# A change to a kernel

A Trainium2 kernel in Tile. Each change is traced through the code before it is run; then its result is given, and at the end why.

## The inputs

From the reference program:

~~~python
kernel_name = 'mk_gnn_ffn_d2_gnn_r32_6ed72a'
~~~

The reference program's inputs, by name, type and shape:

~~~text
x: float32 [3125, 256]
src: int32 [50000]
dst: int32 [50000]
edge_attr_3: float32 [50000, 3]
edge_type_64: int32 [50000]
L0_gnn_query_emb: float32 [256]
L0_gnn_Wq: float32 [256, 256]
L0_gnn_bq: float32 [256]
L0_gnn_Wk: float32 [256, 256]
L0_gnn_bk: float32 [256]
L0_gnn_Wv: float32 [256, 256]
L0_gnn_bv: float32 [256]
L0_gnn_rel_w: float32 [64, 64]
L0_gnn_Wo: float32 [256, 256]
L0_gnn_bo: float32 [256]
L0_gnn_gamma: float32 [256]
L0_gnn_beta: float32 [256]
L0_ffn_attention_mask: float32 [8, 1, 1, 128]
L0_ffn_wr: float32 [256, 1]
L0_ffn_br: float32 [1]
L0_ffn_w1: float32 [256, 1024]
L0_ffn_b1: float32 [1024]
L0_ffn_w2: float32 [1024, 256]
L0_ffn_b2: float32 [256]
L1_gnn_lin_src_w0: float32 [64, 64]
L1_gnn_lin_src_w1: float32 [64, 64]
L1_gnn_lin_dst_w0: float32 [64, 64]
L1_gnn_lin_dst_w1: float32 [64, 64]
L1_gnn_tp1_w00: float32 [64, 64]
L1_gnn_tp1_w11: float32 [64, 64]
L1_gnn_tp1_w01: float32 [64, 64]
L1_gnn_tp1_w10: float32 [64, 64]
L1_gnn_tp2_w00: float32 [64, 64]
L1_gnn_tp2_w11: float32 [64, 64]
L1_gnn_tp2_w01: float32 [64, 64]
L1_gnn_tp2_w10: float32 [64, 64]
L1_gnn_lin_hidden_w0: float32 [64, 64]
L1_gnn_lin_hidden_w1: float32 [64, 64]
L1_gnn_lin_scalar_w: float32 [64, 64]
L1_ffn_Wr: float32 [256, 8]
L1_ffn_W1s: float32 [256, 1024]
L1_ffn_b1s: float32 [1024]
L1_ffn_W2s: float32 [1024, 256]
L1_ffn_b2s: float32 [256]
L1_ffn_W1p: float32 [8, 256, 1024]
L1_ffn_b1p: float32 [8, 1024]
L1_ffn_W2p: float32 [8, 1024, 256]
L1_ffn_b2p: float32 [8, 256]
~~~

## The kernel

This version passes the check below. Parts that the changes do not touch are left out, as marked.

~~~python
import math
from contextlib import ExitStack
import numpy as np
import concourse.bass as bass
import concourse.tile as tile
from concourse import mybir
F32 = mybir.dt.float32
F32R = mybir.dt.float32r
BF = mybir.dt.bfloat16
I32 = mybir.dt.int32
AF = mybir.ActivationFunctionType
OP = mybir.AluOpType
AX = mybir.AxisListType
PSUM = bass.MemoryType.PSUM
DRAM = bass.MemoryType.DRAM
N, D, E = 3125, 256, 50000
NT = (N + 127) // 128
NPAD = NT * 128
LAST = N - (NT - 1) * 128
NS = 392
NG = NS // 4
NB = 8
NBAT = (NG + NB - 1) // NB
BIG = 3.0e38
PADV = 1 << 20
EPS = 1e-5
NSL, NST = 32, 28
def dap(a, off, ap):
    return bass.AP(tensor=a.tensor, offset=a.offset + off, ap=ap)
class Kern:
    def __init__(self, tc, a, out):
        self.tc, self.nc, self.a, self.out = tc, tc.nc, a, out
    def pool(self, name, bufs=1, space=None, ctx=None, side=None):
# ... lines 34 to 39 stand in the diff
        c = self.cp = self.pool("consts")
        self.dp = self.pool("dram", space=DRAM)
        ji = c.tile([128, 128], I32, name="ji")
        nc.gpsimd.iota(ji, pattern=[[1, 128]], base=0, channel_multiplier=-1)
        self.idf = c.tile([128, 128], F32, name="idf")
        nc.vector.tensor_scalar(self.idf, ji, 0.0, None, op0=OP.is_equal)
        self.idb = c.tile([128, 128], BF, name="idb")
        nc.vector.tensor_copy(self.idb, self.idf)
        self.iof = c.tile([128, 128], F32, name="iof")
        nc.gpsimd.iota(self.iof, pattern=[[1, 128]], base=0, channel_multiplier=0,
                       allow_small_or_imprecise_dtypes=True)
        self.iop = c.tile([128, 1], F32, name="iop")
        nc.gpsimd.iota(self.iop, pattern=[[1, 1]], base=0, channel_multiplier=1,
                       allow_small_or_imprecise_dtypes=True)
# ... lines 54 to 59 left out
        self.ones = c.tile([128, 128], F32, name="ones")
        nc.vector.memset(self.ones, 1.0)
    def split(self, pool, src, shape, name, bufs=None, lo_engine=None):
        nc = self.nc
        kw = {} if bufs is None else {"bufs": bufs}
        hi = pool.tile(shape, F32R, name=name + "h", **kw)
        lo = pool.tile(shape, F32R, name=name + "l", **kw)
        nc.scalar.copy(hi, src)
        (lo_engine or nc.vector).tensor_tensor(lo, src, hi.bitcast(F32), op=OP.subtract)
        return hi, lo
    def mm3(self, out, lh, ll, rh, rl, start, stop):
        nc = self.nc
# ... lines 72 to 91 stand in the diff
                nc.scalar.activation(y[:, t, :], x[:, t, :], AF.Identity, bias=mb[:, i:i + 1], scale=rs[:, i:i + 1])
            else:
                nc.vector.tensor_scalar(y[:, t, :], x[:, t, :], rs[:, i:i + 1], mb[:, i:i + 1],
                                        op0=OP.mult, op1=OP.add)
    def meta(self):
        nc, a, dp = self.nc, self.a, self.dp
        cp = self.mp = self.pool("metac")
        src, dst, typ, att = a["src"], a["dst"], a["edge_type_64"], a["edge_attr_3"]
        self.srcT = cp.tile([128, NS], I32, name="srcT")
# ... lines 101 to 105 left out
        self.sh = cp.tile([128, NS, 3], F32, name="sh")
# ... lines 107 to 117 left out
            def rows(dest, ap, w, wid, base=0):
                for j in range(3):
                    lo = 1 if (base < 0 and j == 0) else 0
                    nc.sync.dma_start(dest[lo:128, j, 0:wid], dap(ap, w * (128 * (128 * j + lo) + base),
                                                                 [[128 * w, 128 - lo], [1, wid]]))
                if base < 0:
                    nc.sync.dma_start(dest[0:1, 0, w:wid], dap(ap, 0, [[wid, 1], [1, wid - w]]))
                nc.sync.dma_start(dest[0:6, 3, 0:wid], dap(ap, w * (128 * 384 + base), [[128 * w, 6], [1, wid]]))
                k = w * (E - 128 * 390 - base)
                nc.sync.dma_start(dest[6:7, 3, 0:k], dap(ap, w * (128 * 390 + base), [[k, 1], [1, k]]))
# ... lines 128 to 166 left out
            dg = p.tile([128, 4, 128], F32, name="dg")
# ... lines 168 to 176 left out
                    pt = ps.tile([128, 128], F32, name="pt", tag="ps")
# ... lines 178 to 210 left out
            po = ps.tile([128, NG], F32, name="po", tag="ps")
# ... lines 212 to 249 left out
        nc, a, cp, dp = self.nc, self.a, self.cp, self.dp
        self.qtab = dp.tile([NPAD + 128, 256], F32, name="qtab")
        self.kvtab = dp.tile([NPAD, 512], F32, name="kvtab")
        self.nfd = dp.tile([NPAD, 256], F32, name="nfd")
# ... lines 254 to 258 left out
            nf = p.tile([128, NT, 256], F32, name="nf0")
# ... lines 260 to 292 left out
                    pt = ps.tile([128, 2, 128], F32, name="pt")
# ... lines 294 to 302 left out
                    kv = w.tile([128, 512], F32, name="kv")
# ... lines 304 to 308 left out
    def gnn0(self):
        nc, a, tc = self.nc, self.a, self.tc
        self.agg0 = self.dp.tile([N + 128, 264], F32, name="agg0")
        PF = 3
        with ExitStack() as ctx:
# ... lines 314 to 335 left out
            DG, TY, QW, KV, OT, OY, QE, RE, SC, EX, US, CV, PN, OH = ({} for _ in range(14))
# ... lines 337 to 372 left out
                    SC[b] = w2.tile([128, 4, 32], F32, name="sc")
# ... lines 374 to 406 left out
            def msteps(b):
# ... lines 408 to 440 left out
                scan(ff, PN[b][:, 0], st, CV[b][:, 0:1], False)
                scan(fb, PN[b][:, 1], st, CV[b][:, 1:2], True)
                nc.vector.tensor_tensor(ff, ff, fb, op=OP.max)
                nc.vector.tensor_tensor(ff, st, ff, op=OP.subtract)
                nc.scalar.activation(fb, ff, AF.Exp)
                ex = mi[:, 128:256]
                nc.tensor.transpose(ex, fb, self.idf)
# ... lines 448 to 472 stand in the diff
                PA[g] = pa
            def evac(g):
                AB[g] = w2.tile([128, 260], F32, name="ab")
                nc.scalar.copy(AB[g], PA.pop(g))
            def comb(g):
                b, i = divmod(g, NB)
                pu = PU[g] = p1.tile([128, 260], F32, name="pu")
                nc.tensor.matmul(pu, lhsT=TG.pop(g), rhs=AB.pop(g), start=True, stop=True)
                if g and i:
                    nc.tensor.matmul(pu[0:1, :], lhsT=self.oc[:, g:g + 1], rhs=US[g - 1], start=False, stop=True,
                                     skip_group_check=True)
                elif g:
# ... lines 485 to 493 stand in the diff
                rv = nc.sync.value_load(self.bg[0:1, g:g + 1], min_val=0, max_val=N)
                nc.sync.dma_start(self.agg0[bass.ds(rv, 128), 0:260], US[g])
            AB, PA = {}, {}
# ... lines 497 to 499 left out
            def pump():
                if mq and next(mq[0], mq) is mq:
                    mq.pop(0)
# ... lines 503 to 539 left out
    def tile_rows(self, t):
        return LAST if t == NT - 1 else 128
    def ffn_weights(self, p, w1, w2, name, stage, bufs=None):
        nc = self.nc
        kw = {} if bufs is None else {"bufs": bufs}
        res = []
        for nm, src, shape, pat in (("1", w1, [128, 2, 1024], "(c p) f -> p c f"),
                                    ("2", w2, [128, 8, 256], "(c p) f -> p c f")):
            f = stage.tile(shape, F32, name=name + nm + "f", tag="stage")
            nc.sync.dma_start(f, src.rearrange(pat, p=128))
            hi = p.tile(shape, F32R, name=name + nm + "h", **kw)
            lo = p.tile(shape, F32R, name=name + nm + "l", **kw)
            nc.scalar.copy(hi, f)
            nc.vector.tensor_tensor(lo, f, hi.bitcast(F32), op=OP.subtract)
            if nm == "1":
                res.append([lambda c, s, t=t: t[:, c, s] for t in (hi, lo)])
            else:
                res.append([lambda f, t=t: t[:, f, :] for t in (hi, lo)])
        return res
    def xsplit(self, w, ps, tiles, name):
        nc = self.nc
        n = 128 * len(tiles)
        pt = ps.tile([128, 2, 256], F32, name="pt")
        for i, xt in enumerate(tiles):
            for c in range(2):
                nc.tensor.transpose(pt[:, c, 128 * i:128 * i + 128], xt[:, 128 * c:128 * c + 128], self.idf)
        hi = w.tile([128, 2, 256], F32R, name=name + "h")
        lo = w.tile([128, 2, 256], F32R, name=name + "l")
        nc.scalar.copy(hi[:, :, 0:n], pt[:, :, 0:n])
        nc.vector.tensor_tensor(lo[:, :, 0:n], pt[:, :, 0:n], hi[:, :, 0:n].bitcast(F32), op=OP.subtract)
        return hi, lo, n
    def ffn(self, w, ph, py, xh, xl, n, w1, w2, b1, act, emit, bias=None):
        nc = self.nc
        hs = []
        for f2 in range(4):
            p = ph.tile([128, 2, 256], F32, name="ph")
            for k in range(2):
                f = 2 * f2 + k
                for c in range(2):
                    s = slice(128 * f, 128 * f + 128)
                    self.mm3(p[:, k, 0:n], w1[0](c, s), w1[1](c, s), xh[:, c, 0:n], xl[:, c, 0:n],
                             c == 0, c == 1)
            h = w.tile([128, 2, 256], F32, name="h")
# ... lines 583 to 590 stand in the diff
        y = py.tile([128, 2, 256], F32, name="py")
        for i in range(n // 128):
            if bias is not None:
                nc.tensor.matmul(y[:, i, :], lhsT=bias[0][i], rhs=bias[1], start=True, stop=False)
            for f in range(8):
                s = slice(128 * i, 128 * i + 128)
                hh, hl = hs[f // 2]
                self.mm3(y[:, i, :], hh[:, f % 2, s], hl[:, f % 2, s], w2[0](f), w2[1](f),
                         f == 0 and bias is None, f == 7)
            emit(i, y[:, i, :])
    def bcast(self, p, ap, n, name, eng=None):
# ... lines 602 to 743 stand in the diff
        self.ru = gp.tile([128, 128], F32, name="ru")
# ... lines 745 to 826 stand in the diff
        PF = 3
        with ExitStack() as ctx:
            ftp = self.pool("g1ft", bufs=PF + 4, ctx=ctx)
            w2 = self.pool("g1w2", bufs=2, ctx=ctx)
            w3 = self.pool("g1w3", bufs=3, ctx=ctx)
            pp = self.pool("g1pp", bufs=1, space=PSUM, ctx=ctx)
            FT, XT, HT, EO, G3, OR, OC_, AB, TG, US, PA, PU = ({} for _ in range(12))
# ... lines 834 to 839 left out
            def dots(g):
                sh = self.sh[:, 4 * g:4 * g + 4, :, None].to_broadcast([128, 4, 3, 64])
# ... lines 842 to 863 left out
                nm = w3.tile([128, 4], F32, name="nm")
# ... lines 865 to 895 left out
                pa = PA[g] = pp.tile([128, 256], F32, name="pa")
# ... lines 897 to 915 left out
                pu = PU[g] = pp.tile([128, 256], F32, name="pu")
# ... lines 917 to 978 left out
            pt = ps.tile([128, 2, 256], F32, name="pt")
# ... lines 980 to 988 left out
                    f = stg.tile([128, 1024], F32, name="stg")
# ... lines 990 to 1006 left out
                    ag = w.tile([128, 256], F32, name="ag", bufs=3)
# ... lines 1008 to 1014 left out
                    pl = ps.tile([128, 2, 256], F32, name="py")
# ... lines 1016 to 1025 left out
            cd = p.tile([128, 8, NT], F32, name="cd")
# ... lines 1027 to 1056 left out
            tri = p.tile([128, 128], F32, name="tri")
            nc.vector.tensor_scalar(tri, self.iof, self.iop, None, op0=OP.is_gt)
            fl = lambda x: x.rearrange("p e t -> p (e t)")
            pr = ps.tile([128, 2, 256], F32, name="pt")
# ... lines 1061 to 1110 left out
                pm = ps.tile([128, 2, 256], F32, name="pt")
# ... lines 1112 to 1127 left out
                def emit(i, y):
                    nc.vector.tensor_copy(yt[:, i, :], y)
                    if i:
                        nc.scalar.dma_start(self.ybuf[256 * s:256 * s + 256].rearrange("(i p) d -> p i d", p=128), yt)
# ... lines 1132 to 1164 left out
        nv = nc.values_load(self.badi, min_val=0, max_val=1 << 20)
# ... lines 1166 to 1217 left out
    def general0(self):
        nc, a = self.nc, self.a
        def body(p, ps, off, n, gather, across, eq, old):
# ... lines 1221 to 1230 left out
            sc = p.tile([128, 4], F32, name="gsc")
# ... lines 1232 to 1236 left out
            for h in range(4):
                nc.vector.tensor_tensor(t, msk, across(sc[:, h:h + 1]), op=OP.add)
                nc.vector.tensor_reduce(mx[:, h:h + 1], t, axis=AX.X, op=OP.max)
            new = p.tile([128, 264], F32, name="gnew")
            nc.vector.tensor_tensor(new[:, 260:264], mx, old[:, 260:264], op=OP.max)
            s1 = p.tile([128, 4], F32, name="gs1")
            nc.vector.tensor_tensor(s1, old[:, 260:264], new[:, 260:264], op=OP.subtract)
# ... lines 1244 to 1258 stand in the diff
    def general1(self):
        nc, a = self.nc, self.a
        def body(p, ps, off, n, gather, across, eq, old):
            ft = p.tile([128, 576], F32, name="gft")
            gather(ft[:, 0:512], self.ftab, 0)
# ... lines 1264 to 1315 left out
            pa = ps.tile([128, 256], F32, name="gpa1")
# ... lines 1317 to 1320 left out
    def body(self):
        ET = mybir.EngineType
        tc = self.tc
        with ExitStack() as outer:
            self.ctx = outer
            self.consts()
            with ExitStack() as ctx:
                self.ctx = ctx
                self.meta()
                self.qkv()
                with tc.manual_schedule(engines={ET.SP, ET.Pool}):
                    self.gnn0()
# ... lines 1333 to 1339 stand in the diff
                self.general1()
            self.ctx = outer
            self.moe()
NAMES = ["x", "src", "dst", "edge_attr_3", "edge_type_64"] + ["L0_gnn_" + k for k in (
    "query_emb", "Wq", "bq", "Wk", "bk", "Wv", "bv", "rel_w", "Wo", "bo", "gamma", "beta")] + [
    "L0_ffn_" + k for k in ("wr", "br", "w1", "b1", "w2", "b2")] + ["L1_gnn_" + k for k in (
    "lin_src_w0", "lin_src_w1", "tp1_w00", "tp1_w11", "tp1_w01", "tp1_w10", "tp2_w00", "tp2_w11", "tp2_w01",
    "tp2_w10", "lin_hidden_w0", "lin_hidden_w1", "lin_scalar_w")] + ["L1_ffn_" + k for k in (
# ... lines 1348 to 1362 left out
~~~

## The check

Each version is built for the chip and then run in the instruction-level simulator with its race detector on. The run must end, and the outputs must be finite and agree with the reference within bounds. A version can fail by a data race, a semaphore race, a deadlock, NaN or inf, wrong values, a read of memory that it has not written, or a refusal by the build. The simulator fills memory that was never written with NaN and refuses most reads of bytes that still belong to an earlier tile. Tile gives a tile its slot at its first write; tiles of one tag take their slots in the order in which the code first writes them, while other ready work may be reordered; a deadlock over slots is found when the kernel is built.

## Change 1, to the kernel above

~~~diff
--- before.py
+++ after.py
@@ -34,6 +34,8 @@
         kw = {} if space is None else {"space": space}
         if side is not None:
             kw["side"] = side
+        if space != DRAM:
+            kw["reuse_waits"] = "tile"
         return (ctx or self.ctx).enter_context(self.tc.tile_pool(name=name, bufs=bufs, **kw))
     def consts(self):
         nc = self.nc
@@ -72,20 +74,37 @@
         nc.tensor.matmul(out, lhsT=lh, rhs=rh, start=start, stop=False)
         nc.tensor.matmul(out, lhsT=lh, rhs=rl, start=False, stop=False)
         nc.tensor.matmul(out, lhsT=ll, rhs=rh, start=False, stop=stop)
+    def rsqrt(self, pool, v, n, nm):
+        nc = self.nc
+        i = pool.tile([128, n], I32, name=nm + "ri")
+        nc.vector.tensor_scalar(i, v.bitcast(I32), 1, None, op0=OP.arith_shift_right)
+        nc.vector.tensor_scalar(i, i, -1.0, float(0x5F3759DF), op0=OP.mult, op1=OP.add)
+        y = i.bitcast(F32)
+        t = pool.tile([128, n], F32, name=nm + "rt")
+        for _ in range(3):
+            nc.vector.scalar_tensor_tensor(t, y, -0.5, y, op0=OP.mult, op1=OP.mult)
+            nc.vector.tensor_tensor(t, t, v, op=OP.mult)
+            nc.vector.scalar_tensor_tensor(y, t, 1.5, y, op0=OP.add, op1=OP.mult)
+        return y
+    def stats(self, pool, tiles, nm):
+        nc = self.nc
+        n = len(tiles)
+        mv = pool.tile([128, n, 2], F32, name=nm + "mv")
+        for i, x in enumerate(tiles):
+            st = pool.tile([128, 6], F32, name=nm + "st", bufs=4)
+            nc.vector.bn_stats(st, x)
+            nc.vector.bn_aggr(mv[:, i, :], st)
+        v = pool.tile([128, n], F32, name=nm + "v")
+        nc.vector.tensor_scalar(v, mv[:, :, 1], EPS, None, op0=OP.add)
+        return mv[:, :, 0], self.rsqrt(pool, v, n, nm)
+    def shift(self, pool, mean, rs, nm):
+        mb = pool.tile([128, mean.shape[-1]], F32, name=nm + "mb")
+        self.nc.vector.scalar_tensor_tensor(mb, mean, -1.0, rs, op0=OP.mult, op1=OP.mult)
+        return mb
     def layernorm(self, pool, x, y, t0, t1, nm):
         nc = self.nc
-        n = t1 - t0
-        mv = pool.tile([128, n, 2], F32, name=nm + "mv")
-        for t in range(t0, t1):
-            st = pool.tile([128, 6], F32, name=nm + "st", bufs=4)
-            nc.vector.bn_stats(st, x[:, t, :])
-            nc.vector.bn_aggr(mv[:, t - t0, :], st)
-        rs = pool.tile([128, n], F32, name=nm + "rs")
-        nc.vector.tensor_scalar(rs, mv[:, :, 1], EPS, None, op0=OP.add)
-        nc.scalar.activation(rs, rs, AF.Sqrt)
-        nc.vector.reciprocal(rs, rs)
-        mb = pool.tile([128, n], F32, name=nm + "mb")
-        nc.vector.scalar_tensor_tensor(mb, mv[:, :, 0], -1.0, rs, op0=OP.mult, op1=OP.mult)
+        mean, rs = self.stats(pool, [x[:, t, :] for t in range(t0, t1)], nm)
+        mb = self.shift(pool, mean, rs, nm)
         for t in range(t0, t1):
             i = t - t0
             if t % 2:
@@ -448,25 +467,22 @@
                 yield
                 EX[b] = w3.tile([128, 4, 32], F32, name="ex")
                 nc.scalar.copy(fl(EX[b]), ex)
-            VE, TG, PU = {}, {}, {}
+            TG, PU = {}, {}
             def vex(g, half):
                 b, i = divmod(g, NB)
                 if half == 0:
-                    VE[g] = w2.tile([128, 4, 4, 65], F32, name="ve")
-                    nc.vector.tensor_copy(VE[g][:, :, :, 64],
+                    nc.vector.tensor_copy(KV[g][:, :, 252:256],
                                           EX[b][:, :, 4 * i:4 * i + 4].rearrange("p h s -> p s h"))
-                ve = VE[g]
                 for s in (2 * half, 2 * half + 1):
                     for h in range(4):
-                        nc.scalar.activation(ve[:, s, h, 0:64], KV[g][:, s, 256 + 64 * h:320 + 64 * h], AF.Copy,
-                                             scale=EX[b][:, h, 4 * i + s:4 * i + s + 1])
+                        v = KV[g][:, s, 256 + 64 * h:320 + 64 * h]
+                        nc.scalar.activation(v, v, AF.Copy, scale=EX[b][:, h, 4 * i + s:4 * i + s + 1])
             def aggr(g):
                 b, i = divmod(g, NB)
-                ve = VE.pop(g)
                 pa = p1.tile([128, 260], F32, name="pa")
                 for s in range(4):
                     nc.tensor.matmul(pa[32 * s:32 * s + 32, :], lhsT=OH[b][:, 4 * i + s, :],
-                                     rhs=ve[:, s].rearrange("p h d -> p (h d)"), start=True, stop=True,
+                                     rhs=KV[g][:, s, 252:512], start=True, stop=True,
                                      tile_position=(0, 32 * s))
                 TG[g] = w3.tile([128, 128], F32, name="tg")
                 nc.vector.tensor_scalar(TG[g], self.iof, self.valc[:, g:g + 1], None, op0=OP.is_equal)
@@ -485,9 +501,9 @@
                     of = w2.tile([128, 4], F32, name="of")
                     nc.vector.tensor_scalar(of, CV[b][:, 2:6], self.oc[:, g:g + 1], None, op0=OP.mult)
                     for h in range(4):
-                        nc.tensor.matmul(pu[0:1, 65 * h:65 * h + 65], lhsT=of[:, h:h + 1],
-                                         rhs=US[g - 1][:, 65 * h:65 * h + 65], start=False, stop=True,
-                                         skip_group_check=True)
+                        for sl in (slice(h, h + 1), slice(4 + 64 * h, 68 + 64 * h)):
+                            nc.tensor.matmul(pu[0:1, sl], lhsT=of[:, h:h + 1], rhs=US[g - 1][:, sl], start=False,
+                                             stop=True, skip_group_check=True)
             def fin(g):
                 US[g] = w3.tile([128, 260], F32, name="us")
                 nc.scalar.copy(US[g], PU.pop(g))
@@ -583,8 +599,8 @@
             for k in range(2):
                 f = 2 * f2 + k
                 nc.scalar.activation(h[:, k, 0:n], p[:, k, 0:n], act, bias=b1[:, f:f + 1])
-            hh = w.tile([128, 2, 256], F32R, name="hh", bufs=6)
-            hl = w.tile([128, 2, 256], F32R, name="hl", bufs=6)
+            hh = w.tile([128, 2, 256], F32R, name="hh", bufs=5)
+            hl = w.tile([128, 2, 256], F32R, name="hl", bufs=5)
             nc.scalar.copy(hh[:, :, 0:n], h[:, :, 0:n])
             nc.vector.tensor_tensor(hl[:, :, 0:n], h[:, :, 0:n], hh[:, :, 0:n].bitcast(F32), op=OP.subtract)
             hs.append((hh, hl))
@@ -602,142 +618,206 @@
         t = p.tile([128, n], F32, name=name)
         (eng or self.nc.sync).dma_start(t, dap(ap, 0, [[0, 128], [1, n]]))
         return t
-    def colload(self, p, ap, k, name):
+    def colload(self, p, ap, k, name, eng=None):
         t = p.tile([128, k], F32, name=name)
-        self.nc.sync.dma_start(t, dap(ap, 0, [[1, 128], [128, k]]))
+        (eng or self.nc.sync).dma_start(t, dap(ap, 0, [[1, 128], [128, k]]))
         return t
     def mid(self):
         nc, a, cp, dp = self.nc, self.a, self.cp, self.dp
         KK = 1561
         x2 = self.x2
+        self.ftab = dp.tile([NPAD, 512], F32, name="ftab")
         with ExitStack() as ctx:
             p = self.pool("mid", ctx=ctx)
+            ps = self.pool("midp", bufs=2, space=PSUM, ctx=ctx)
+            with ExitStack() as c2:
+                stg = self.pool("mids", ctx=c2)
+                wof = stg.tile([128, 2, 256], F32, name="wof")
+                nc.sync.dma_start(wof, a["L0_gnn_Wo"].rearrange("(c p) f -> p c f", p=128))
+                woh, wol = self.split(p, wof, [128, 2, 256], "wo")
+                w1, w2 = self.ffn_weights(p, a["L0_ffn_w1"], a["L0_ffn_w2"], "f0", stg)
+                wxh, wxl = self.g1weights(p, stg, ps)
             w = self.pool("midw", bufs=2, ctx=ctx)
-            stg = self.pool("mids", ctx=ctx)
-            ps = self.pool("midp", bufs=2, space=PSUM, ctx=ctx)
-            wof = stg.tile([128, 2, 256], F32, name="wof", tag="stage")
-            nc.sync.dma_start(wof, a["L0_gnn_Wo"].rearrange("(c p) f -> p c f", p=128))
-            woh, wol = self.split(p, wof, [128, 2, 256], "wo")
-            w1, w2 = self.ffn_weights(p, a["L0_ffn_w1"], a["L0_ffn_w2"], "f0", stg)
-            b1 = self.colload(p, a["L0_ffn_b1"], 8, "b1")
-            b2 = self.bcast(p, a["L0_ffn_b2"], 256, "b2")
-            bo = self.bcast(p, a["L0_gnn_bo"], 256, "bo")
-            gam = self.bcast(p, a["L0_gnn_gamma"], 256, "gam")
-            bet = self.bcast(p, a["L0_gnn_beta"], 256, "bet")
-            wr = self.bcast(p, a["L0_ffn_wr"], 256, "wr")
-            br = self.bcast(p, a["L0_ffn_br"], 1, "br")
+            q = nc.scalar
+            b1 = self.colload(p, a["L0_ffn_b1"], 8, "b1", q)
+            b2 = self.bcast(p, a["L0_ffn_b2"], 256, "b2", q)
+            bo = self.bcast(p, a["L0_gnn_bo"], 256, "bo", q)
+            gam = self.bcast(p, a["L0_gnn_gamma"], 256, "gam", q)
+            bet = self.bcast(p, a["L0_gnn_beta"], 256, "bet", q)
+            wr = self.bcast(p, a["L0_ffn_wr"], 256, "wr", q)
+            br = self.bcast(p, a["L0_ffn_br"], 1, "br", q)
             xu = p.tile([128, NT, 256], F32, name="xu")
-            r = x2
             wv = p.tile([128, NT], F32, name="wv")
             CH = 5
-            for t0 in range(0, NT, CH):
-                for t in range(t0, t0 + CH):
-                    rows = self.tile_rows(t)
-                    ag = w.tile([128, 4, 65], F32, name="ag", bufs=3)
-                    v = w.tile([128, 256], F32, name="v", bufs=3)
-                    nf = w.tile([128, 256], F32, name="nf", bufs=3)
-                    if rows < 128:
-                        nc.gpsimd.memset(ag, 0.0)
-                    nc.sync.dma_start(ag[:rows].rearrange("p h d -> p (h d)"), self.agg0[128 * t:128 * t + rows, 0:260])
-                    nc.sync.dma_start(v, self.kvtab[128 * t:128 * t + 128, 256:512])
-                    nc.sync.dma_start(nf, self.nfd[128 * t:128 * t + 128, :])
-                    no = w.tile([128, 4], F32, name="no", bufs=3)
-                    rd = w.tile([128, 4], F32, name="rd", bufs=3)
-                    nc.vector.tensor_scalar(no, ag[:, :, 64], 0.0, None, op0=OP.is_equal)
-                    nc.vector.tensor_tensor(rd, ag[:, :, 64], no, op=OP.add)
-                    nc.vector.reciprocal(rd, rd)
-                    m = w.tile([128, 256], F32, name="m", bufs=3)
-                    nc.vector.tensor_tensor(m.rearrange("p (h d) -> p h d", h=4), ag[:, :, 0:64],
-                                            rd[:, :, None].to_broadcast([128, 4, 64]), op=OP.mult)
-                    nc.vector.scalar_tensor_tensor(m, v, no[:, 0:1], m, op0=OP.mult, op1=OP.add)
-                    mh, ml, _ = self.xsplit(w, ps, [m], "m")
-                    po = ps.tile([128, 2, 256], F32, name="po")
-                    for c in range(2):
-                        self.mm3(po[:, 0, :], mh[:, c, 0:128], ml[:, c, 0:128], woh[:, c, :], wol[:, c, :],
-                                 c == 0, c == 1)
-                    nc.gpsimd.tensor_tensor(nf, nf, bo, op=OP.add)
-                    nc.vector.tensor_tensor(r[:, t, :], po[:, 0, :], nf, op=OP.add)
-                self.layernorm(w, r, r, t0, t0 + CH, "lnr")
-                for t in range(t0, t0 + CH):
-                    rows = self.tile_rows(t)
-                    x = w.tile([128, 256], F32, name="xin", bufs=3)
-                    if rows < 128:
-                        nc.gpsimd.memset(x, 0.0)
-                    nc.sync.dma_start(x[:rows], a["x"][128 * t:128 * t + rows, :])
-                    nc.gpsimd.tensor_tensor(x, x, bet, op=OP.add)
-                    nc.vector.tensor_tensor(r[:, t, :], r[:, t, :], gam, op=OP.mult)
-                    nc.vector.tensor_tensor(r[:, t, :], r[:, t, :], x, op=OP.add)
-                self.layernorm(w, r, xu, t0, t0 + CH, "lnu")
-                for t in range(t0, t0 + CH):
+            def front(t0):
+                ld = {}
+                for n_ in ("ag", "v", "nf", "x"):
+                    ld[n_] = w.tile([128, CH, 260 if n_ == "ag" else 256], F32, name=n_,
+                                    bufs=1 if n_ in ("v", "nf") else 2)
+                rows = lambda ap: ap.rearrange("(t p) d -> p t d", p=128)
+                full = CH if t0 + CH < NT else CH - 1
+                r0, r1 = 128 * t0, 128 * (t0 + full)
+                for n_, ap in (("ag", self.agg0[:, 0:260]), ("x", a["x"])):
+                    if full < CH:
+                        nc.gpsimd.memset(ld[n_][:, full, :], 0.0)
+                        nc.sync.dma_start(ld[n_][:LAST, full, :], ap[r1:N])
+                    nc.sync.dma_start(ld[n_][:, 0:full, :], rows(ap[r0:r1]))
+                nc.sync.dma_start(ld["v"], rows(self.kvtab[r0:r0 + 128 * CH, 256:512]))
+                nc.sync.dma_start(ld["nf"], rows(self.nfd[r0:r0 + 128 * CH, :]))
+                den, m = ld["ag"][:, :, 0:4], ld["ag"][:, :, 4:260]
+                no = w.tile([128, CH, 4], F32, name="no")
+                rd = w.tile([128, CH, 4], F32, name="rd")
+                nc.vector.tensor_scalar(no, den, 0.0, None, op0=OP.is_equal)
+                nc.vector.tensor_tensor(rd, den, no, op=OP.add)
+                nc.vector.reciprocal(rd, rd)
+                for i in range(CH):
+                    nc.scalar.activation(ld["v"][:, i, :], ld["v"][:, i, :], AF.Copy, scale=no[:, i, 0:1])
+                m4 = m.rearrange("p t (h d) -> p t h d", h=4)
+                nc.vector.tensor_tensor(m4, m4, rd[:, :, :, None].to_broadcast([128, CH, 4, 64]), op=OP.mult)
+                nc.gpsimd.tensor_tensor(m, m, ld["v"], op=OP.add)
+                nc.gpsimd.tensor_tensor(ld["nf"], ld["nf"], bo[:, None, :].to_broadcast([128, CH, 256]), op=OP.add)
+                nc.gpsimd.tensor_tensor(ld["x"], ld["x"], bet[:, None, :].to_broadcast([128, CH, 256]), op=OP.add)
+                for i0 in range(0, CH, 2):
+                    k = min(2, CH - i0)
+                    mh, ml, _ = self.xsplit(w, ps, [m[:, i0 + j, :] for j in range(k)], "x")
+                    po = ps.tile([128, 2, 256], F32, name="po", bufs=1)
+                    for j in range(k):
+                        s = slice(128 * j, 128 * j + 128)
+                        for c in range(2):
+                            self.mm3(po[:, j, :], mh[:, c, s], ml[:, c, s], woh[:, c, :], wol[:, c, :],
+                                     c == 0, c == 1)
+                    nc.vector.tensor_tensor(x2[:, t0 + i0:t0 + i0 + k, :], po[:, 0:k, :], ld["nf"][:, i0:i0 + k, :],
+                                            op=OP.add)
+                T = range(t0, t0 + CH)
+                mean, rs = self.stats(w, [x2[:, t, :] for t in T], "s1")
+                nm = w.tile([128, CH], F32, name="nm")
+                nc.vector.tensor_scalar(nm, mean, -1.0, None, op0=OP.mult)
+                for i, t in enumerate(T):
+                    nc.vector.scalar_tensor_tensor(x2[:, t, :], x2[:, t, :], nm[:, i:i + 1], gam,
+                                                   op0=OP.add, op1=OP.mult)
+                    nc.vector.scalar_tensor_tensor(x2[:, t, :], x2[:, t, :], rs[:, i:i + 1], ld["x"][:, i, :],
+                                                   op0=OP.mult, op1=OP.add)
+                mean, rs = self.stats(w, [x2[:, t, :] for t in T], "s2")
+                mb = self.shift(w, mean, rs, "s2")
+                for i, t in enumerate(T):
+                    nc.scalar.activation(xu[:, t, :], x2[:, t, :], AF.Identity, bias=mb[:, i:i + 1],
+                                         scale=rs[:, i:i + 1])
                     j = w.tile([128, 256], F32, name="junk")
                     nc.vector.scalar_tensor_tensor(j, xu[:, t, :], 1.0, wr, op0=OP.mult, op1=OP.mult,
                                                    accum_out=wv[:, t:t + 1])
-            nc.vector.tensor_scalar(wv, wv, br, None, op0=OP.add)
-            wk = p.tile([128, NT], F32, name="wk")
-            pad = p.tile([128, 1], F32, name="pad")
-            nc.vector.tensor_scalar(pad, self.iop, LAST - 0.5, -BIG, op0=OP.is_gt, op1=OP.mult)
-            nc.vector.tensor_copy(wk, wv)
-            nc.vector.tensor_tensor(wk[:, NT - 1:NT], wk[:, NT - 1:NT], pad, op=OP.add)
-            wb = p.tile([128, NT, 128], F32, name="wb")
-            for t0 in range(0, NT, 4):
-                n = min(4, NT - t0)
-                pt = ps.tile([128, 4, 128], F32, name="pt")
-                for k in range(n):
-                    nc.tensor.transpose(pt[:, k, :], wk[:, t0 + k:t0 + k + 1].to_broadcast([128, 128]), self.idf)
-                nc.scalar.copy(wb[:, t0:t0 + n, :], pt[:, 0:n, :])
-            cnt = p.tile([128, NT], F32, name="cnt")
-            for t in range(NT):
-                j = w.tile([128, NT * 128], BF, name="junkb", bufs=1)
-                nc.vector.tensor_scalar(j, wb.rearrange("p t q -> p (t q)"), wk[:, t:t + 1], 0.0, op0=OP.is_gt,
-                                        op1=OP.add, accum_out=cnt[:, t:t + 1])
-            cand = p.tile([128, NT], F32, name="cand")
-            nc.vector.tensor_scalar(cand, cnt, KK - 0.5, None, op0=OP.is_lt)
-            cc = p.tile([128, NT], F32, name="cc")
-            nc.vector.tensor_scalar(cc, cnt, 1.0, None, op0=OP.add)
-            nc.vector.tensor_tensor(cc, cc, cand, op=OP.mult)
-            c1 = p.tile([128, 1], F32, name="c1")
-            nc.vector.tensor_reduce(c1, cc, axis=AX.X, op=OP.max)
-            pt = ps.tile([128, 4, 128], F32, name="pt")
-            nc.tensor.transpose(pt[:, 0, :], c1.to_broadcast([128, 128]), self.idf)
-            am = p.tile([128, 1], F32, name="am")
-            nc.vector.tensor_reduce(am, pt[:, 0, :], axis=AX.X, op=OP.max)
-            eq = p.tile([128, NT], F32, name="eq")
-            nc.vector.tensor_scalar(eq, cc, am, None, op0=OP.is_equal)
-            tri = p.tile([128, 128], F32, name="tri")
-            nc.vector.tensor_scalar(tri, self.iof, self.iop, None, op0=OP.is_gt)
-            pp = ps.tile([128, 4, 128], F32, name="pt")
-            nc.tensor.matmul(pp[:, 0, 0:NT], lhsT=tri, rhs=eq, start=True, stop=True)
-            nc.tensor.matmul(pp[:, 1, 0:NT], lhsT=self.ones, rhs=eq, start=True, stop=True)
-            ex = p.tile([128, NT + 1], F32, name="exs")
-            zz = p.tile([128, NT], F32, name="zz")
-            nc.vector.memset(ex, 0.0)
-            nc.vector.memset(zz, 1.0)
-            nc.vector.tensor_tensor_scan(ex[:, 1:], zz, pp[:, 1, 0:NT], 0.0, op0=OP.mult, op1=OP.add)
-            pos = p.tile([128, NT], F32, name="pos")
-            nc.vector.tensor_tensor(pos, pp[:, 0, 0:NT], ex[:, 0:NT], op=OP.add)
-            lim = p.tile([128, 1], F32, name="lim")
-            nc.vector.tensor_scalar(lim, am, -1.0, KK + 1.0 - 0.5, op0=OP.mult, op1=OP.add)
-            nc.vector.tensor_scalar(pos, pos, lim, None, op0=OP.is_lt)
-            nc.vector.tensor_tensor(pos, pos, eq, op=OP.mult)
-            sel = p.tile([128, NT], F32, name="sel")
-            nc.vector.tensor_scalar(sel, cc, am, None, op0=OP.is_lt)
-            nc.vector.tensor_tensor(sel, sel, cand, op=OP.mult)
-            nc.vector.tensor_tensor(sel, sel, pos, op=OP.add)
-            nc.vector.tensor_tensor(sel, sel, wv, op=OP.mult)
-            for t0 in range(0, NT, 2):
+                    nc.gpsimd.tensor_tensor(x2[:, t, :], x2[:, t, :], xu[:, t, :], op=OP.add)
+            def ffn0(t0):
                 ts = [t for t in (t0, t0 + 1) if t < NT]
-                xh, xl, n = self.xsplit(w, ps, [xu[:, t, :] for t in ts], "m")
-                def emit(i, y, ts=ts):
-                    t = ts[i]
-                    yb = w.tile([128, 256], F32, name="yb")
-                    nc.vector.tensor_tensor(yb, y, b2, op=OP.add)
-                    nc.gpsimd.tensor_tensor(xu[:, t, :], xu[:, t, :], x2[:, t, :], op=OP.add)
-                    nc.vector.scalar_tensor_tensor(x2[:, t, :], yb, sel[:, t:t + 1], xu[:, t, :],
+                xh, xl, n = self.xsplit(w, ps, [xu[:, t, :] for t in ts], "x")
+                def emit(i, y):
+                    nc.vector.tensor_tensor(xu[:, ts[i], :], y, b2, op=OP.add)
+                self.ffn(w, ps, ps, xh, xl, n, w1, w2, b1, AF.Gelu_apprx_tanh, emit)
+            def topk():
+                nc.vector.tensor_scalar(wv, wv, br, None, op0=OP.add)
+                wk = p.tile([128, NT], F32, name="wk")
+                pad = p.tile([128, 1], F32, name="pad")
+                nc.vector.tensor_scalar(pad, self.iop, LAST - 0.5, -BIG, op0=OP.is_gt, op1=OP.mult)
+                nc.vector.tensor_copy(wk, wv)
+                nc.vector.tensor_tensor(wk[:, NT - 1:NT], wk[:, NT - 1:NT], pad, op=OP.add)
+                wb = p.tile([128, NT, 128], F32, name="wb")
+                for t0 in range(0, NT, 4):
+                    n = min(4, NT - t0)
+                    pt = ps.tile([128, 4, 128], F32, name="pt")
+                    for k in range(n):
+                        nc.tensor.transpose(pt[:, k, :], wk[:, t0 + k:t0 + k + 1].to_broadcast([128, 128]), self.idf)
+                    nc.scalar.copy(wb[:, t0:t0 + n, :], pt[:, 0:n, :])
+                pi = p.tile([128, 1], I32, name="tpi")
+                nc.vector.tensor_copy(pi, self.iop)
+                pre = p.tile([128, 1], I32, name="tpre")
+                nc.vector.memset(pre, 0)
+                cd = p.tile([128, 1], I32, name="tcd")
+                tm = p.tile([128, 1], I32, name="ttm")
+                ct = p.tile([128, 1], F32, name="tct")
+                dg = p.tile([128, 1], I32, name="tdg")
+                junk = p.tile([128, NT * 128], BF, name="junkb")
+                def to_float(o, key):
+                    nc.vector.tensor_scalar(o, key, 31, None, op0=OP.arith_shift_right)
+                    nc.vector.tensor_scalar(o, o, 0, None, op0=OP.bitwise_not)
+                    nc.vector.tensor_scalar(o, o, -2147483648, None, op0=OP.bitwise_or)
+                    nc.vector.tensor_tensor(o, o, key, op=OP.bitwise_xor)
+                for sh, dig in ((25, 128), (18, 128), (11, 128), (4, 128), (0, 16)):
+                    nc.vector.tensor_scalar(cd, pi, sh, None, op0=OP.logical_shift_left)
+                    nc.vector.tensor_tensor(cd, cd, pre, op=OP.bitwise_or)
+                    to_float(tm, cd)
+                    nc.vector.memset(tm[0:1, :], 0)
+                    nc.vector.tensor_scalar(junk, wb.rearrange("p t q -> p (t q)"), tm.bitcast(F32), 0.0, op0=OP.is_ge,
+                                            op1=OP.add, accum_out=ct)
+                    nc.vector.tensor_scalar(ct, ct, KK - 0.5, None, op0=OP.is_gt)
+                    nc.vector.memset(ct[0:1, :], 0.0)
+                    pt = ps.tile([128, 4, 128], F32, name="pt")
+                    nc.tensor.matmul(pt[:, 0, 0:1], lhsT=self.ones[0:dig, :], rhs=ct[0:dig, :], start=True, stop=True)
+                    nc.vector.tensor_copy(dg, pt[:, 0, 0:1])
+                    nc.vector.tensor_scalar(dg, dg, sh, None, op0=OP.logical_shift_left)
+                    nc.vector.tensor_tensor(pre, pre, dg, op=OP.bitwise_or)
+                to_float(tm, pre)
+                thr = tm.bitcast(F32)
+                eq = p.tile([128, NT], F32, name="eq")
+                nc.vector.tensor_scalar(eq, wk, thr, None, op0=OP.is_equal)
+                sel = p.tile([128, NT], F32, name="sel")
+                ngt = p.tile([128, 1], F32, name="ngt")
+                nc.vector.tensor_scalar(sel, wk, thr, 0.0, op0=OP.is_gt, op1=OP.add, accum_out=ngt)
+                tri = p.tile([128, 128], F32, name="tri")
+                nc.vector.tensor_scalar(tri, self.iof, self.iop, None, op0=OP.is_gt)
+                pp = ps.tile([128, 4, 128], F32, name="pt")
+                nc.tensor.matmul(pp[:, 0, 0:NT], lhsT=tri, rhs=eq, start=True, stop=True)
+                nc.tensor.matmul(pp[:, 1, 0:NT], lhsT=self.ones, rhs=eq, start=True, stop=True)
+                nc.tensor.matmul(pp[:, 2, 0:1], lhsT=self.ones, rhs=ngt, start=True, stop=True)
+                ex = p.tile([128, NT + 1], F32, name="exs")
+                nc.vector.memset(ex, 0.0)
+                nc.vector.tensor_tensor_scan(ex[:, 1:], self.ones[:, 0:NT], pp[:, 1, 0:NT], 0.0,
+                                             op0=OP.mult, op1=OP.add)
+                pos = p.tile([128, NT], F32, name="pos")
+                nc.vector.tensor_tensor(pos, pp[:, 0, 0:NT], ex[:, 0:NT], op=OP.add)
+                nc.vector.tensor_scalar(pos, pos, pp[:, 2, 0:1], KK - 0.5, op0=OP.add, op1=OP.is_lt)
+                nc.vector.tensor_tensor(pos, pos, eq, op=OP.mult)
+                nc.vector.tensor_tensor(sel, sel, pos, op=OP.add)
+                nc.vector.tensor_tensor(sel, sel, wv, op=OP.mult)
+                return sel
+            def back(T, sel):
+                for t in T:
+                    nc.vector.scalar_tensor_tensor(x2[:, t, :], xu[:, t, :], sel[:, t:t + 1], x2[:, t, :],
                                                    op0=OP.mult, op1=OP.add)
-                self.ffn(w, ps, ps, xh, xl, n, w1, w2, b1, AF.Gelu_apprx_tanh, emit)
-    def g1prep(self):
+                mean, rs = self.stats(w, [x2[:, t, :] for t in T], "s3")
+                mb = self.shift(w, mean, rs, "s3")
+                for i, t in enumerate(T):
+                    f = xu[:, t, :]
+                    nc.scalar.activation(f, x2[:, t, :], AF.Identity, bias=mb[:, i:i + 1], scale=rs[:, i:i + 1])
+                    nc.gpsimd.tensor_tensor(x2[:, t, :], x2[:, t, :], f, op=OP.add)
+                fh, fl, _ = self.xsplit(w, ps, [xu[:, t, :] for t in T], "x")
+                po = ps.tile([128, 2, 256], F32, name="po", bufs=1)
+                row = w.tile([128, 2, 512], F32, name="row")
+                for i, t in enumerate(T):
+                    s = slice(128 * i, 128 * i + 128)
+                    for c in range(2):
+                        self.mm3(po[:, i, :], fh[:, c, s], fl[:, c, s], wxh[:, c, :], wxl[:, c, :], c == 0, c == 1)
+                    nc.gpsimd.tensor_copy(row[:, i, 0:192].rearrange("p (m u) -> p m u", m=3),
+                                          xu[:, t, 64:256].rearrange("p (u m) -> p m u", m=3))
+                    nc.gpsimd.tensor_copy(row[:, i, 448:512], xu[:, t, 0:64])
+                k = len(T)
+                nc.scalar.copy(row[:, 0:k, 192:448], po[:, 0:k, :])
+                nc.sync.dma_start(self.ftab[128 * T[0]:128 * (T[0] + k)].rearrange("(t p) d -> p t d", p=128),
+                                  row[:, 0:k, :])
+            order = []
+            nf0 = 0
+            for c in range(NT // CH):
+                front(CH * c)
+                while c < NT // CH - 1 and 2 * nf0 + 2 <= CH * (c + 1):
+                    ffn0(2 * nf0)
+                    nf0 += 1
+            sel = topk()
+            NB2 = (NT + 1) // 2
+            done = 0
+            for i in range(nf0, NB2):
+                ffn0(2 * i)
+            for i in range(NB2):
+                back([t for t in (2 * i, 2 * i + 1) if t < NT], sel)
+    def g1weights(self, keep, p, ps):
         nc, a, dp = self.nc, self.a, self.dp
-        self.ftab = dp.tile([NPAD, 512], F32, name="ftab")
         gp = self.mp
         self.wab = gp.tile([128, 128], F32, name="wab")
         self.lsc = gp.tile([128, 64], F32, name="lsc")
@@ -745,82 +825,61 @@
         wxd = dp.tile([256, 256], F32, name="wxd")
         im, it, s3 = 1.0 / 8.0, 1.0 / math.sqrt(128.0), 1.0 / math.sqrt(3.0)
         c1 = im * im * it
-        x2 = self.x2
-        with ExitStack() as ctx:
-            p = self.pool("g1s", ctx=ctx)
-            w = self.pool("g1sw", bufs=2, ctx=ctx)
-            ps = self.pool("g1sp", bufs=2, space=PSUM, ctx=ctx)
-            M = {}
-            for n_ in ("lin_src_w0", "lin_src_w1", "tp1_w00", "tp1_w11", "tp1_w01", "tp1_w10", "tp2_w00", "tp2_w11",
-                       "tp2_w01", "tp2_w10", "lin_hidden_w0", "lin_hidden_w1"):
-                M[n_] = p.tile([64, 64], F32, name=n_)
-                nc.sync.dma_start(M[n_], a["L1_gnn_" + n_])
-            for k in range(2):
-                nc.sync.dma_start(self.lsc[64 * k:64 * k + 64, :], a["L1_gnn_lin_scalar_w"])
-            nc.vector.tensor_scalar(self.lsc[0:64], self.lsc[0:64], im, None, op0=OP.mult)
-            nc.vector.tensor_scalar(self.lsc[64:128], self.lsc[64:128], 0.01, -im, op0=OP.mult, op1=OP.mult)
-            def prod(lhsT, rhs, name, scale, out=None):
-                m, n = lhsT.shape[-1], rhs.shape[-1]
-                q = ps.tile([128, 128], F32, name="q")
-                nc.tensor.matmul(q[:m, :n], lhsT=lhsT, rhs=rhs, start=True, stop=True)
-                t = p.tile([m, n], F32, name=name) if out is None else out
-                nc.vector.tensor_scalar(t, q[:m, :n], scale, None, op0=OP.mult)
-                return t
-            def tr(x, name):
-                q = ps.tile([128, 128], F32, name="q")
-                nc.tensor.transpose(q[:64, :64], x, self.idf[0:64, 0:64])
-                t = p.tile([64, 64], F32, name=name)
-                nc.vector.tensor_copy(t, q[:64, :64])
-                return t
-            l0, l1 = tr(M["lin_src_w0"], "l0t"), tr(M["lin_src_w1"], "l1t")
-            zab = p.tile([64, 128], F32, name="zab")
-            prod(M["tp1_w00"], l0, "", c1, zab[:, 0:64])
-            prod(M["tp1_w11"], l1, "", c1 * s3, zab[:, 64:128])
-            prod(zab, M["lin_hidden_w0"], "", 1.0, self.wab[:, 0:64])
-            nc.vector.tensor_scalar(self.wab[:, 64:128], self.wab[:, 0:64], -1.0, None, op0=OP.mult)
-            wabT = prod(M["lin_hidden_w0"], zab, "wabT", 1.0)
-            zc = prod(M["tp1_w01"], l0, "zc", c1)
-            zd = prod(M["tp1_w10"], l1, "zd", c1)
-            wcT = p.tile([64, 128], F32, name="wcT")
-            nc.vector.memset(wcT, 0.0)
-            prod(M["lin_hidden_w1"], zc, "", 1.0, wcT[:, 0:64])
-            wdT = p.tile([64, 128], F32, name="wdT")
-            nc.vector.memset(wdT, 0.0)
-            prod(M["lin_hidden_w1"], zd, "", 1.0, wdT[:, 64:128])
-            t11 = p.tile([64, 64], F32, name="t11")
-            nc.vector.tensor_scalar(t11, M["tp2_w11"], s3, None, op0=OP.mult)
-            for o_, l2, r1, r2 in ((0, wdT, M["tp2_w00"], t11), (64, wcT, M["tp2_w01"], M["tp2_w10"])):
-                q = ps.tile([128, 128], F32, name="q")
-                nc.tensor.matmul(q[:, 0:64], lhsT=wabT, rhs=r1, start=True, stop=False)
-                nc.tensor.matmul(q[:, 0:64], lhsT=l2, rhs=r2, start=False, stop=True)
-                nc.vector.tensor_scalar(self.ru[:, o_:o_ + 64], q[:, 0:64], it, None, op0=OP.mult)
-            r2 = prod(wcT[:, 0:64], t11, "r2", it)
-            u3 = prod(wdT[:, 64:128], M["tp2_w10"], "u3", it)
-            z = p.tile([128, 512], F32, name="zz")
-            nc.gpsimd.memset(z, 0.0)
-            nc.sync.dma_start(wxd.rearrange("(c p) f -> p c f", p=128), z.rearrange("p (c f) -> p c f", c=2))
-            nc.sync.dma_start(wxd[0:64, 192:256], r2)
-            for m in range(3):
-                nc.sync.dma_start(dap(wxd, (64 + m) * 256 + 64 * m, [[768, 64], [1, 64]]), u3)
-            wx = p.tile([128, 2, 256], F32, name="wx")
-            nc.sync.dma_start(wx, wxd.rearrange("(c p) f -> p c f", p=128))
-            wxh, wxl = self.split(p, wx, [128, 2, 256], "wx")
-            CH = 5
-            f = p.tile([128, NT, 256], F32, name="f")
-            for t0 in range(0, NT, CH):
-                self.layernorm(w, x2, f, t0, t0 + CH, "ln2")
-                for t in range(t0, t0 + CH):
-                    fh, fl, _ = self.xsplit(w, ps, [f[:, t, :]], "f")
-                    q = ps.tile([128, 256], F32, name="qx")
-                    for c in range(2):
-                        self.mm3(q, fh[:, c, 0:128], fl[:, c, 0:128], wxh[:, c, :], wxl[:, c, :], c == 0, c == 1)
-                    row = w.tile([128, 512], F32, name="row")
-                    nc.gpsimd.tensor_copy(row[:, 0:192].rearrange("p (m u) -> p m u", m=3),
-                                          f[:, t, 64:256].rearrange("p (u m) -> p m u", m=3))
-                    nc.scalar.copy(row[:, 192:448], q)
-                    nc.gpsimd.tensor_copy(row[:, 448:512], f[:, t, 0:64])
-                    nc.sync.dma_start(self.ftab[128 * t:128 * t + 128, :], row)
-                    nc.gpsimd.tensor_tensor(x2[:, t, :], x2[:, t, :], f[:, t, :], op=OP.add)
+        M = {}
+        for n_ in ("lin_src_w0", "lin_src_w1", "tp1_w00", "tp1_w11", "tp1_w01", "tp1_w10", "tp2_w00", "tp2_w11",
+                   "tp2_w01", "tp2_w10", "lin_hidden_w0", "lin_hidden_w1"):
+            M[n_] = p.tile([64, 64], F32, name=n_)
+            nc.sync.dma_start(M[n_], a["L1_gnn_" + n_])
+        for k in range(2):
+            nc.sync.dma_start(self.lsc[64 * k:64 * k + 64, :], a["L1_gnn_lin_scalar_w"])
+        nc.vector.tensor_scalar(self.lsc[0:64], self.lsc[0:64], im, None, op0=OP.mult)
+        nc.vector.tensor_scalar(self.lsc[64:128], self.lsc[64:128], 0.01, -im, op0=OP.mult, op1=OP.mult)
+        def prod(lhsT, rhs, name, scale, out=None):
+            m, n = lhsT.shape[-1], rhs.shape[-1]
+            q = ps.tile([128, 128], F32, name="po", bufs=1)
+            nc.tensor.matmul(q[:m, :n], lhsT=lhsT, rhs=rhs, start=True, stop=True)
+            t = p.tile([m, n], F32, name=name) if out is None else out
+            nc.vector.tensor_scalar(t, q[:m, :n], scale, None, op0=OP.mult)
+            return t
+        def tr(x, name):
+            q = ps.tile([128, 128], F32, name="po", bufs=1)
+            nc.tensor.transpose(q[:64, :64], x, self.idf[0:64, 0:64])
+            t = p.tile([64, 64], F32, name=name)
+            nc.vector.tensor_copy(t, q[:64, :64])
+            return t
+        l0, l1 = tr(M["lin_src_w0"], "l0t"), tr(M["lin_src_w1"], "l1t")
+        zab = p.tile([64, 128], F32, name="zab")
+        prod(M["tp1_w00"], l0, "", c1, zab[:, 0:64])
+        prod(M["tp1_w11"], l1, "", c1 * s3, zab[:, 64:128])
+        prod(zab, M["lin_hidden_w0"], "", 1.0, self.wab[:, 0:64])
+        nc.vector.tensor_scalar(self.wab[:, 64:128], self.wab[:, 0:64], -1.0, None, op0=OP.mult)
+        wabT = prod(M["lin_hidden_w0"], zab, "wabT", 1.0)
+        zc = prod(M["tp1_w01"], l0, "zc", c1)
+        zd = prod(M["tp1_w10"], l1, "zd", c1)
+        wcT = p.tile([64, 128], F32, name="wcT")
+        nc.vector.memset(wcT, 0.0)
+        prod(M["lin_hidden_w1"], zc, "", 1.0, wcT[:, 0:64])
+        wdT = p.tile([64, 128], F32, name="wdT")
+        nc.vector.memset(wdT, 0.0)
+        prod(M["lin_hidden_w1"], zd, "", 1.0, wdT[:, 64:128])
+        t11 = p.tile([64, 64], F32, name="t11")
+        nc.vector.tensor_scalar(t11, M["tp2_w11"], s3, None, op0=OP.mult)
+        for o_, l2, r1, r2 in ((0, wdT, M["tp2_w00"], t11), (64, wcT, M["tp2_w01"], M["tp2_w10"])):
+            q = ps.tile([128, 128], F32, name="po", bufs=1)
+            nc.tensor.matmul(q[:, 0:64], lhsT=wabT, rhs=r1, start=True, stop=False)
+            nc.tensor.matmul(q[:, 0:64], lhsT=l2, rhs=r2, start=False, stop=True)
+            nc.vector.tensor_scalar(self.ru[:, o_:o_ + 64], q[:, 0:64], it, None, op0=OP.mult)
+        r2 = prod(wcT[:, 0:64], t11, "r2", it)
+        u3 = prod(wdT[:, 64:128], M["tp2_w10"], "u3", it)
+        z = p.tile([128, 512], F32, name="zz")
+        nc.gpsimd.memset(z, 0.0)
+        nc.sync.dma_start(wxd.rearrange("(c p) f -> p c f", p=128), z.rearrange("p (c f) -> p c f", c=2))
+        nc.sync.dma_start(wxd[0:64, 192:256], r2)
+        for m in range(3):
+            nc.sync.dma_start(dap(wxd, (64 + m) * 256 + 64 * m, [[768, 64], [1, 64]]), u3)
+        wx = p.tile([128, 2, 256], F32, name="wx")
+        nc.sync.dma_start(wx, wxd.rearrange("(c p) f -> p c f", p=128))
+        return self.split(keep, wx, [128, 2, 256], "wx")
     def gnn1(self):
         nc, a, tc = self.nc, self.a, self.tc
         self.agg1 = self.dp.tile([N + 128, 256], F32, name="agg1")
@@ -1244,15 +1303,15 @@
             nc.scalar.activation(s1, s1, AF.Exp)
             nc.vector.tensor_tensor(sc, sc, new[:, 260:264], op=OP.subtract)
             nc.scalar.activation(sc, sc, AF.Exp)
-            ve = p.tile([128, 4, 65], F32, name="gve")
-            nc.vector.tensor_tensor(ve[:, :, 0:64], kv[:, 256:512].rearrange("p (h d) -> p h d", h=4),
+            v4 = lambda x: x.rearrange("p (h d) -> p h d", h=4)
+            nc.vector.tensor_tensor(v4(kv[:, 256:512]), v4(kv[:, 256:512]),
                                     sc[:, :, None].to_broadcast([128, 4, 64]), op=OP.mult)
-            nc.vector.tensor_copy(ve[:, :, 64], sc)
+            nc.vector.tensor_copy(kv[:, 252:256], sc)
             pa = ps.tile([128, 260], F32, name="gpa")
-            nc.tensor.matmul(pa, lhsT=eq, rhs=ve.rearrange("p h d -> p (h d)"), start=True, stop=True)
-            nv = new[:, 0:260].rearrange("p (h d) -> p h d", h=4)
-            nc.vector.tensor_tensor(nv, old[:, 0:260].rearrange("p (h d) -> p h d", h=4),
-                                    s1[:, :, None].to_broadcast([128, 4, 65]), op=OP.mult)
+            nc.tensor.matmul(pa, lhsT=eq, rhs=kv[:, 252:512], start=True, stop=True)
+            nc.vector.tensor_tensor(new[:, 0:4], old[:, 0:4], s1, op=OP.mult)
+            nc.vector.tensor_tensor(v4(new[:, 4:260]), v4(old[:, 4:260]),
+                                    s1[:, :, None].to_broadcast([128, 4, 64]), op=OP.mult)
             nc.vector.tensor_tensor(new[:, 0:260], new[:, 0:260], pa, op=OP.add)
             return new
         self.general(264, body)
@@ -1333,7 +1392,6 @@
                 self.general0()
                 self.x2 = self.pool("xp", ctx=outer, side="right").tile([128, NT, 256], F32, name="x2")
                 self.mid()
-                self.g1prep()
                 self.zfill()
                 with tc.manual_schedule(engines={ET.SP, ET.Pool}):
                     self.gnn1()
~~~

### Trace

1. Inventory, in diff order.
 - `pool`: every non-DRAM pool gets `reuse_waits="tile"`.
 - `rsqrt`, `stats`, `shift`: new; tags `nm`+`ri/rt/mv/st/v/mb`. `layernorm` calls them.
 - `vex`, `aggr`: tile `ve` goes; `KV[g]` columns 252:512 are the matmul operand.
 - `comb`: carry slices follow the order [4 denominators][256 values].
 - `ffn`: `hh`, `hl` go from 6 slots to 5.
 - `mid`: weights staged in a pool that closes; chunked `front`, `ffn0`, radix `topk`, `back`; `po` has one bank.
 - `g1weights`: the old `g1prep` weight algebra, in `mids` and tag `po`.
 - `general0`: the same column order. `body`: `g1prep` call removed.

2. `reuse_waits`: what the keyword does in the builder is not printed. Nothing printed shows an ordering being dropped.

3. `rsqrt`: `i` = bits of v shifted right by 1, then `-1.0*i + 0x5F3759DF`. For v = 1 this is 1597463007 − 532676608 = 1064786399, positive and below 2^31. The Trainium skill states that vector arithmetic is fp32 inside, so the seed is rounded by some tens of units, which Newton absorbs. Each trip forms t = −0.5·y·y·v, then y = (t+1.5)·y; three trips reach fp32 precision. v is at least EPS, so no zero enters. `y` is a view of `i`, written before it is read. Closed.

4. `vex`: does overwriting K columns 252:256 destroy input that is still needed? The copied value is `EX[b]`, the exponential of batch b's scores, so batch b's products have consumed K already. `tensor_copy` writes [128,4,4] from `p h s -> p s h`, matching shapes. The value scaling is in place on columns 256+64h, disjoint from 252:256. Each ACT instruction reads and writes the same elements in the same order.

5. `aggr`: `rhs=KV[g][:, s, 252:512]` is 260 columns, 1040 bytes of output, within a 2 KiB bank. Four quadrants each use `start=True`; their zero regions are separate. `KV[g]` now lives until these matmuls instead of until `vex`. Its slot count and the loop calling `vex`, `aggr` and the gathers are left out. A gather placed between them would wait longer, but a cycle needs `aggr` to depend on that gather, and no printed line makes it do so. Whether an unseen line pops `KV` cannot be seen.

6. `comb`: for h=0 the slices are 0:1 and 4:68; for h=3, 3:4 and 196:260. Together they cover 0:260 once. The first matmul into `pu` starts all 260 columns, so bits are set and the carry adds. `fin` stores 260 columns to `agg0`. `front` reads `den` as 0:4 and values as 4:260. Consistent.

7. `general0`: `kv[:, 252:256]` receives `sc` after `sc` has been computed from the scores. `new[:, 0:4]`, `new[:, 4:260]` and `new[:, 260:264]` cover 264. The addition of `pa` covers 0:260 in the same order.

8. `hh`/`hl` with 5 slots: one `ffn` call holds four pairs until its `y` matmuls. The next call's first tile takes slot 5; its second takes the slot released after those matmuls, which do not depend on the next call. No cycle.

9. PSUM in `mid`: `pt` 2, `po` 1, `ph` 2, `py` 2, totalling 7 of 8 banks. In `prod` and `tr` the single `po` is written, evacuated, then rewritten; no result needs two at once. In `front`, `po[:, 0]` finishes its six matmuls before `po[:, 1]` starts and clears bits, so nothing is lost.

10. SBUF in `mid`, bytes per partition. `p`: wo 4096, FFN weights 32768, wx 4096, five broadcasts 5120, `xu` 25600, `wb` 12800, `junkb` 6400, `tri` 512: 91392. `w`: `ag` 10400, `v` and `nf` 10240, `x` 10240, `xh`/`xl` 8192, `h` 4096, `hh`/`hl` 20480, `row` 8192, `junk` 2048: 73888. With `x2` 25600 the sum is 190880, plus roughly 2900 of small tiles and about 9900 of printed `consts` and `metac`: near 203700 of about 212,800 (about 208 KiB). Some tiles on lines 54 to 59, 101 to 105 and 107 to 117 are not printed; the total cannot be closed, but room of about 9.1 KB remains for them. `mids` has closed before `w` opens.

11. `front`, first trip: t0=0, full=5, rows 0:640. Last: t0=20, full=4, r0=2560, r1=3072; `ap[3072:3125]` is 53 = LAST rows into slot 4 after the memset; the rest arrives with `rows(ap[2560:3072])`. `kvtab` and `nfd` rows reach 3200 = NPAD, the range read before. Empty nodes: no=1, rd=1, m=0+v. The multiply has three free dimensions [5,4,64]; `rd` broadcasts its last. The GpSimd operands here (`m`, `v`, `nf`, `bo`, `x`, `bet`, `xu`, `x2`) are all SBUF, as the Trainium skill requires.

12. `front` arithmetic: (x2−mean)·gam, then ·rs + (x+bet), equals the old order. `xu` is the second norm, and `x2 += xu` reads `xu` before `ffn0` rewrites it. Can `ffn0` read an unwritten tile? c=0 admits tiles 0–3 of 0–4; c=1 up to 9; c=2 up to 13; c=3 up to 19; pairs 10, 11, 12 come after all fronts, the last holding tile 24 alone. For n=128 `xsplit`, `hh` and `y` read only written columns.

13. `topk`: digits cover bits 31–25, 24–18, 17–11, 10–4, 3–0. `to_float`: top bit set gives the key without its sign; clear gives its complement. Key 0 would be a NaN, but partition 0 is zeroed before the compare. The largest first-pass candidate is 0x7E000000 and the most negative 0xFDFFFFFF, both finite. Each count at least 1561 sets 1; partition 0 is zeroed, so summing over partitions 1 to dig−1 gives the digit. The last pass contracts 16 partitions only. The count lands in fp32 `ct`; bf16 `junk` is only the 0/1 map, as before.

14. Ties: `pos + ngt < 1560.5` equals the removed `pos < KK+0.5−am`, since am was the greater-than count plus one. The three matmuls in `pp` use columns 0:25, 128:153 and 256, each single, so bit clearing is harmless. The pointer scalar `pp[:, 2, 0:1]` is in PSUM beside an SBUF tensor; only one tensor is read from PSUM in any instruction.

15. `back`: xu·sel + x2, with xu now y+b2 and x2 already including the norm, reproduces the old sum. `row` columns 0:192, 192:448, 448:512 fill 512; the last store covers rows 3072:3200. `wxh` is in `p`, alive here. `wab`, `lsc`, `ru` come from `self.mp` and `ftab` is made before use, so removing `g1prep` leaves no reader without a writer.

16. No fault is found in the printed lines. The riskiest new access is the overwrite of `KV[g][:, :, 252:256]`; its input `EX[b]` exists only after the K products of that batch. Remaining doubt is the longer life of `KV` slots and the unprinted SBUF tiles. The forecast is a pass.

Verdict before the run: it passes the check (chance of passing: 80 in 100).

### Result

The version passed the check.

## Why change 1 passed

A near version produced NaN or inf:

~~~text
NonfiniteError: ttm_14103 has 1 nan elements, 0.78125%
~~~

From that version to this one:

~~~diff
--- before.py
+++ after.py
@@ -745,4 +745,5 @@
                     nc.vector.tensor_tensor(cd, cd, pre, op=OP.bitwise_or)
                     to_float(tm, cd)
+                    nc.vector.memset(tm[0:1, :], 0)
                     nc.vector.tensor_scalar(junk, wb.rearrange("p t q -> p (t q)"), tm.bitcast(F32), 0.0, op0=OP.is_ge,
                                             op1=OP.add, accum_out=ct)
~~~

The easiest place to break is the first radix trip in `topk`. There `pre` is 0 and partition 0 of `pi` is 0, so `cd` is 0 on that partition.

`to_float` then computes: shift right by 31 gives 0, `bitwise_not` gives 0xFFFFFFFF, the `bitwise_or` leaves it, and the xor with key 0 leaves it. Read through `tm.bitcast(F32)`, that pattern is a NaN. `nc.vector.memset(tm[0:1, :], 0)` replaces it with 0.0 before the `is_ge` reads it.

The near version lacks exactly that line. Its message names `ttm_14103`, one NaN element, 0.78125 %, which is 1 of 128 partitions and matches the tile `ttm` of shape [128, 1]. The rule comes from the code's bit arithmetic plus the message, which shows that a NaN read as float from an intermediate tile is refused.

The other first-trip candidates are finite: partition 127 gives 0x7E000000 and partition 1 gives 0xFDFFFFFF. Zeroing the threshold costs nothing, since `nc.vector.memset(ct[0:1, :], 0.0)` discards partition 0's vote before the matmul with `self.ones[0:dig, :]`. That line stands outside the near diff, so by the code the near version's digits would be unaffected by the NaN; whether its outputs were right is not run.

On a chip. No chip run of this version is shown, and a pass in the simulator leaves that open.

The trace in hindsight. The forecast was right. Step 13 decided it: it derived that key 0 becomes a NaN and named the zeroing of partition 0 before the compare, which the near version's message confirms. The sums 91392, 73888 and 190880 recount, as do the bounds on pairs in step 12 and the tie limit 1560.5. Step 16 ranked the `KV` overwrite as riskiest rather than this line. Step 2 rested on the unprinted meaning of `reuse_waits`, step 5 on the left-out loop and `KV` slots, and step 10 on unprinted tiles; the pass settles these for the build and simulator only.

To carry over. When integer keys are mapped to floats by bit operations, as in this radix select, evaluate the all-zero key and the extreme candidates as float patterns, and check that any NaN pattern is overwritten before the first float read even if its result is later discarded.
